# A change to a kernel

A Trainium2 kernel in raw Bass for eight cores. Each change is traced through the code before it is run; then its result is given, and at the end why.

## The inputs

From the reference program:

~~~python
kernel_name = 'mk_vit_tower_d1_tok_img256_r4_15c676'
~~~

The reference program's inputs, by name, type and shape, before any split over the cores:

~~~text
x: float32 [32, 64, 64, 64]
L0_tok_ln_q_w: float32 [64]
L0_tok_ln_q_b: float32 [64]
L0_tok_Wq: float32 [64, 64]
L0_tok_ln_kv_w: float32 [64]
L0_tok_ln_kv_b: float32 [64]
L0_tok_Wkv: float32 [128, 64]
L0_tok_proj_w: float32 [64, 64]
L0_tok_proj_b: float32 [64]
L0_attn_f_in_proj_w: float32 [256, 64]
L0_attn_f_in_proj_b: float32 [256]
L0_attn_f_x_proj_w: float32 [384, 128]
L0_attn_f_x_proj_b: float32 [384]
L0_attn_f_dt_bias: float32 [128]
L0_attn_f_A_log: float32 [128, 16]
L0_attn_f_D_skip: float32 [128]
L0_attn_f_out_proj_w: float32 [64, 128]
L0_attn_f_out_proj_b: float32 [64]
L0_attn_b_in_proj_w: float32 [256, 64]
L0_attn_b_in_proj_b: float32 [256]
L0_attn_b_x_proj_w: float32 [384, 128]
L0_attn_b_x_proj_b: float32 [384]
L0_attn_b_dt_bias: float32 [128]
L0_attn_b_A_log: float32 [128, 16]
L0_attn_b_D_skip: float32 [128]
L0_attn_b_out_proj_w: float32 [64, 128]
L0_attn_b_out_proj_b: float32 [64]
L0_attn_norm_w: float32 [64]
L0_attn_norm_b: float32 [64]
L0_attn_conv_w: float32 [64, 1, 3]
L0_attn_conv_b: float32 [64]
L0_ffn_gate_w: float32 [64, 16]
L0_ffn_gate_b: float32 [16]
L0_ffn_w1: float32 [16, 64, 128]
L0_ffn_w2: float32 [16, 64, 128]
L0_ffn_w3: float32 [16, 128, 64]
~~~

## The kernel

This version passes the check below. Parts that the changes do not touch are left out, as marked.

~~~python
from contextlib import contextmanager
import concourse.bass as bass
from concourse import mybir
F32 = mybir.dt.float32
F16 = mybir.dt.float16
BF16 = mybir.dt.bfloat16
ALU = mybir.AluOpType
ACT = mybir.ActivationFunctionType
AX = mybir.AxisListType
CORES = 8
BATCH, C, SIDE, STRIDE, HEADS = 32 // CORES, 64, 64, 4, 8
T = (SIDE // STRIDE) ** 2
N = STRIDE * STRIDE
PIX = N * T
HALVES = 2
STEPS = BATCH // HALVES
COLS = STEPS * T
DI, SN = 128, 16
SP = DI // HEADS
EXPERTS, HID = 16, 128
EPS = 1e-5
BANK = 512
CH = 2 * BANK
KCH = PIX // CH
RUNS = [("f", 0), ("f", 1), ("b", 0), ("b", 1)]
WIDE = HALVES * T
LANDINGS, DECAYS, STATES, HIDDENS, ACTS = 8, 8, 16, 4, 4
PAIRS = N // 2
PIECES = [(k, 2) for k in range(0, N - 2, 2)] + [(N - 2, 1), (N - 1, 1)]
PICKS = HALVES * T // 128
PE_AT = [
    {"skip": 0, "xi": 0, "dtp": 1, "b": 2, "c": 2},
    {"skip": 1, "out": 0, "variance": 0, "xi": 1, "dtp": 2, "b": 3, "c": 3},
    {"skip": 1, "out": 0, "variance": 0, "xi": 1, "dtp": 2, "b": 3, "c": 3},
    {"skip": 1, "out": 0, "centre": 1, "variance": 1, "gate": 2, "turn": 4},
]
ACT_AT = [
# ... lines 38 to 62 stand in the diff
         ("lnq_w", 1), ("lnq_b", 1), ("lnkv_w", 1), ("lnkv_b", 1), ("proj_b", 1)]
for _d in "fb":
    PARTS += [(_d + "_win", 512), (_d + "_wx", 384), (_d + "_wo", 128 if _d == "f" else 64), (_d + "_alog", 16), (_d + "_bxi", 1),
              (_d + "_bz", 1), (_d + "_bdt", 1), (_d + "_dtb", 1), (_d + "_bB", 1), (_d + "_bC", 1),
              (_d + "_skip", 128), (_d + "_bo", 1)]
PARTS += [("norm_w", 1), ("norm_b", 1), ("conv_w", 3), ("conv_b", 1), ("gate", 32), ("gate_b", 16), ("rank", 16)]
AT, _n = {}, 0
for _name, _w in PARTS:
    AT[_name] = (_n, _w)
    _n += _w
PACKED = _n
EARLY = AT["f_win"][0]
class Core:
    def __init__(self, nc):
        self.nc = nc
        self.sems = {}
        self.weights_in = nc.alloc_semaphore("weights_in")
        self.out_written = nc.alloc_semaphore("out_written")
        self.pack = nc.alloc_sbuf_tensor("pack", [128, PACKED], F32)
        self.bsel = nc.alloc_sbuf_tensor("bsel", [128, 4 * 128], F16)
        self.rsel = nc.alloc_sbuf_tensor("rsel", [96, 4 * 128], BF16)
        self.psel = nc.alloc_sbuf_tensor("psel", [128, 4 * 128], BF16)
# ... lines 85 to 87 left out
        self.cols = nc.alloc_sbuf_tensor("cols", [128, 16], F32)
        self.neg_a = nc.alloc_sbuf_tensor("neg_a", [128, 2 * SP], F32)
        self.h = nc.alloc_sbuf_tensor("h", [128, COLS], F32)
        self.x = nc.alloc_sbuf_tensor("x_norm", [128, COLS], F32)
        self.wo_centred = nc.alloc_sbuf_tensor("wo_centred", [128, C], F32)
        self.w_raw = nc.alloc_sbuf_tensor("w_raw", [128, 2 * EXPERTS * HID], F32)
        self.ident = nc.alloc_sbuf_tensor("ident", [128, 128], F32)
        self.w3 = nc.alloc_sbuf_tensor("w3", [128, EXPERTS * C], F32)
        self.arena_words = 39200
        self.arena = nc.alloc_sbuf_tensor("arena", [128, self.arena_words], F32)
        self.psum = nc.alloc_psum_tensor("psum", [128, 8 * BANK], F32)
        self.used = 0
    def p(self, name, i=0, w=None):
        at, width = AT[name]
# ... lines 102 to 107 left out
    def stage(self):
        self.used, self.sems = 0, {}
# ... lines 110 to 113 left out
    def take(self, words, dtype=F32):
        at, self.used = self.used, self.used + words
        assert self.used <= self.arena_words, self.used
        view = self.arena[:, at:at + words]
        return view if dtype == F32 else view.bitcast(dtype)
    def bank(self, b, n=1):
        return self.psum[:, b * BANK:(b + n) * BANK]
def attention_and_tower(core, xin, params, bsel, rsel, psel, weights, out):
    nc, p, S = core.nc, core.p, core.sem
    xt = [core.take(PIX) for _ in range(STEPS)]
    scaled = core.take(3 * 128)
    xsq = core.take(PIX)
    kq = core.take(PIX)
    mean_t = core.take(8 * T)
    v = [core.take(PIX) for _ in range(STEPS)]
    rf, rf_sq, q_musq, q_rstd, q, av_sum = (core.take(T) for _ in range(6))
    musq = core.take(CH)
    rstd = [core.take(CH) for _ in range(2)]
    prob = [core.take(CH) for _ in range(STEPS)]
    gain = core.take(CH)
    hi = core.take(CH // 2, F16)
    prob16 = core.take(CH // 2, F16)
    top, den, rden = (core.take(TQ) for _ in range(3))
    slot = [core.bank(0, 2), core.bank(2, 2)]
    rows = core.bank(4, 2)
    small = core.bank(6)
    qb = core.bank(7)
    folds, fold_cols, late_folds = core.bank(4), core.bank(5), qb[:, T:]
    fold_out = small[:, 0:1]
    core.used = 0
    t = Tower(core)
    tower_sem = lambda name: core.sem("tower_" + name)
    q_bias, o_bias = core.cols[:, 0:1], core.cols[:, 2:3]
# ... lines 147 to 158 left out
        at = slot_uses.index((kind, s, c)) - 2
        return None if at < 0 else (S(slot_freed[slot_uses[at][0]]), KCH * slot_uses[at][1] + slot_uses[at][2] + 1)
    def chunk(c):
        return slice(c * CH, (c + 1) * CH)
    with nc.Block() as block:
        @block.sync
        def _(sp):
            def load_pixels(s):
                for c in range(KCH):
                    sp.dma_start(xt[s][:, chunk(c)], xin[s][:, chunk(c)]).then_inc(S(f"x_in{s}_{c}"), 16)
# ... lines 169 to 175 left out
            for kept, source in zip((core.w_raw, core.ident, core.w3), weights):
                sp.dma_start(kept[:, :], source).then_inc(core.weights_in, 16)
            tower_sync(sp, core, t, tower_sem, out)
        @block.gpsimd
        def _(pool):
            def mean(s, par):
                for c in range(KCH):
                    pool.wait_ge(S(f"x_in{s}_{c}"), 16)
                pool.wait_ge(S("rf_sum"), s)
                x = xt[par]
                pool.tensor_tensor(mean_t, x[:, 0:8 * T], x[:, 8 * T:16 * T], ALU.add).then_inc(S("mean_part"), 1)
                for i, n in enumerate((4, 2)):
                    pool.wait_ge(S("mean_part"), 3 * s + i - 2)
                    pool.tensor_tensor(mean_t[:, 0:n * T], mean_t[:, 0:n * T], mean_t[:, n * T:2 * n * T], ALU.add)\
# ... lines 190 to 193 left out
                pool.tensor_tensor(rf, mean_t[:, 0:T], mean_t[:, T:2 * T], ALU.add).then_inc(S("rf_sum"), 1)
            def weigh_prob(s):
                pool.wait_ge(S("s_exp"), s + 1)
                pool.tensor_tensor(gain, prob[s], rstd[s], ALU.mult).then_inc(S("gain"), 1)
                pool.wait_ge(S("gain"), s + 1)
                pool.wait_ge(S("inv_den"), s + 1)
                pool.tensor_tensor(by_n(prob[s]), by_n(gain), bcast_n(rden, N), ALU.mult).then_inc(S("prob"), 1)
            def halve_early(s, c):
                pool.wait_ge(S("av"), KCH * s + c + 1)
                early = by_n(v[s])[:, :, c * TQ:(c + 1) * TQ]
                pool.tensor_tensor(early[:, 0:8], early[:, 0:8], early[:, 8:16], ALU.add).then_inc(S("av_half"), 1)
# ... lines 205 to 210 left out
            pool.memset(by_seq(t.decay)[:, :, 0:1], 0.0).then_inc(tower_sem("starts"), 1)
# ... lines 212 to 215 left out
        def _(act):
            def pre_x(s, c):
                if s > 0 and c == 0:
                    act.wait_ge(S("sum_x2"), s)
                act.wait_ge(S(f"x_in{s}_{c}"), 16)
                act.activation(xsq[:, chunk(c)], xt[s][:, chunk(c)], ACT.Square).then_inc(S("x_sq"), 1)
            def pre_rf(s):
                act.wait_ge(S("rf_sum"), s + 1)
                act.activation(rf_sq, rf, ACT.Square, scale=1.0 / N).then_inc(S("rf_sq"), 1)
# ... lines 225 to 228 left out
            def pre_q_square(s):
                act.wait_ge(S("q_stats"), s + 1)
                act.activation(q_musq, small[:, 0:T], ACT.Square, scale=1.0 / N).then_inc(S("q_musq"), 1)
            def pre_q_rstd(s):
# ... lines 233 to 235 left out
                act.activation(q_rstd, q_rstd, ACT.Exp, scale=-0.5).then_inc(S("q_rstd"), 1)
            def pre_x_square(s):
# ... lines 238 to 240 left out
                act.activation(musq, rows, ACT.Square).then_inc(S("x_musq"), 1)
            def pre_x_rstd(s, par):
# ... lines 243 to 245 left out
                act.activation(rstd[par], rstd[par], ACT.Exp, scale=-0.5).then_inc(S("x_rstd"), 1)
            def v_out(s, c):
                act.wait_ge(S("v_mm"), KCH * s + c + 1)
                act.activation(v[s][:, c * CH:(c + 1) * CH], slot_of("v", s, c), ACT.Copy).then_inc(S("v_out"), 1)
# ... lines 250 to 252 left out
            def prob_high(s):
# ... lines 254 to 256 left out
                act.activation(hi, prob[s], ACT.Copy).then_inc(S("prob_hi"), 1)
# ... lines 258 to 290 left out
            act.activation(core.neg_a[:, SP:2 * SP], p("b_alog"), ACT.Exp).then_inc(S("a_exp"), 1)
# ... lines 292 to 309 left out
        def _(dve):
            def mean_first(c):
# ... lines 312 to 316 left out
                dve.tensor_tensor(mean_t[:, 0:CH], xt[0][:, chunk(0)] if c == 1 else mean_t[:, 0:CH],
                                  xt[0][:, chunk(c)], ALU.add).then_inc(S("mean_first"), 1)
            def mean_last():
# ... lines 320 to 323 left out
                dve.tensor_tensor(rf, mean_t[:, 0:T], mean_t[:, T:2 * T], ALU.add).then_inc(S("rf_sum"), 1)
            def scale_weights():
# ... lines 326 to 328 left out
                dve.tensor_scalar(scaled[:, 256:384], p("wv"), p("lnkv_w"), None, ALU.mult).then_inc(S("fold_scaled"), 1)
            def fold():
# ... lines 331 to 335 left out
                dve.tensor_scalar(core.cols[:, 0:1], fold_cols[:, 0:1], C ** -0.5, None, ALU.mult).then_inc(S("folded"), 1)
            def fold_out_bias():
                dve.wait_ge(S("bias_o_mm"), 1)
                dve.tensor_tensor(core.cols[:, 2:3], fold_out, p("proj_b"), ALU.add).then_inc(S("bias_o"), 1)
            def fold_late():
# ... lines 341 to 350 left out
                dve.tensor_scalar(core.neg_a[:, :], core.neg_a[:, :], -1.0, None, ALU.mult).then_inc(S("folded"), 1)
            def pre_q_var(s):
                dve.wait_ge(S("q_musq"), s + 1)
                dve.tensor_tensor(q_rstd, small[:, T:2 * T], q_musq, ALU.subtract).then_inc(S("q_var"), 1)
            def pre_q(s):
                dve.wait_ge(S("q_rstd"), s + 1)
                dve.wait_ge(S("q_mm"), s + 1)
                dve.tensor_tensor(qb[:, 0:T], qb[:, 0:T], q_rstd, ALU.mult).then_inc(S("q_scaled"), 1)
            def pre_x(s, par):
                dve.wait_ge(S("sum_x2"), s + 1)
                dve.wait_ge(S("x_musq"), s + 1)
                dve.tensor_tensor(rstd[par], rows, musq, ALU.subtract).then_inc(S("x_var"), 1)
# ... lines 363 to 371 left out
            def split_prob(s):
# ... lines 373 to 375 left out
                dve.scalar_tensor_tensor(prob16, hi, p("dup"), prob[s], ALU.mult, ALU.add).then_inc(S("prob16"), 1)
            def weigh_v(s, c):
# ... lines 378 to 381 left out
                dve.tensor_tensor(quarter, by_n(slot_of("p", s, c)), quarter, ALU.mult).then_inc(S("av"), 1)
# ... lines 383 to 389 left out
            def halve_first(s):
                dve.wait_ge(S("av"), KCH * (s + 1))
                late = by_n(v[s])[:, :, EARLY_HALVES[s] * TQ:T]
                dve.tensor_tensor(late[:, 0:8], late[:, 0:8], late[:, 8:16], ALU.add).then_inc(S("av_part"), 1)
                dve.wait_ge(S("av_half"), sum(EARLY_HALVES[0:s + 1]))
            def finish(s):
                dve.wait_ge(S("o_mm"), s + 1)
                dve.wait_ge(S("h_base"), s + 1)
                cols = core.h[:, bass.ds(s * T, T)]
                dve.tensor_tensor(cols, qb[:, T:2 * T], cols, ALU.add).then_inc(S("h_out"), 1)
            def scale_scores(s):
                dve.wait_ge(S("scores"), s + 1)
                dve.wait_ge(S("x_rstd"), s + 1)
                dve.tensor_tensor(prob[s], rows, rstd[s], ALU.mult).then_inc(S("s_scaled"), 1)
# ... lines 404 to 406 left out
            def centre_scores(s):
                dve.wait_ge(S("s_max"), s + 1)
                dve.tensor_tensor(by_n(prob[s]), by_n(prob[s]), bcast_n(top, N), ALU.subtract).then_inc(S("s_centred"), 1)
            def sum_exp(s):
                dve.wait_ge(S("s_exp"), s + 1)
                dve.tensor_reduce(den, prob[s].rearrange("p (n t) -> p t n", n=N), AX.X, ALU.add).then_inc(S("s_den"), 1)
# ... lines 413 to 477 left out
        def _(pe):
            def quarters(weights, source):
                for half in range(2):
                    for g in range(4):
                        view = by_n(source)[:, half * 8:half * 8 + 8, g * TQ:(g + 1) * TQ]
                        mm = pe.matmul(rows[32 * g:32 * g + 32, half * BANK:(half + 1) * BANK], weights, view,
                                       start=True, stop=True)
                return mm
# ... lines 486 to 492 left out
            def fold_out_bias():
                pe.wait_ge(S("q_var"), 1)
                pe.matmul(fold_out, p("proj"), core.cols[:, 1:2], start=True, stop=True).then_inc(S("bias_o_mm"), 1)
            def fold_late():
# ... lines 497 to 500 left out
                for i, at in ((1, 0), (2, 256)):
                    mm = pe.matmul(late_folds[:, C + i:C + i + 1], p("b_win", at, 128), p("norm_b"), start=True, stop=True)
                mm.then_inc(S("late_fold_mm"), 1)
# ... lines 504 to 514 left out
            def pre_sum(s, par):
                pe.wait_ge(S("folded"), 1)
                for c in range(KCH):
                    pe.wait_ge(S(f"x_in{s}_{c}"), 16)
# ... lines 519 to 525 left out
            def project(weights, source, dst):
                for b in range(2):
                    mm = pe.matmul(dst[:, b * BANK:(b + 1) * BANK], weights, source[:, b * BANK:(b + 1) * BANK],
                                   start=True, stop=True)
                return mm
            def project_k(s, c):
                pe.wait_ge(S(f"x_in{s}_{c}"), 16)
                pe.wait_ge(*slot_before("k", s, c))
                project(core.wk[:, :], xt[s][:, chunk(c)], slot_of("k", s, c)).then_inc(S("k_mm"), 1)
            def project_v(s, c):
                if s == 0 and c == 0:
                    pe.wait_ge(S("folded"), 1)
                if s == 0:
                    pe.wait_ge(S(f"x_in{s}_{c}"), 16)
# ... lines 540 to 590 left out
            project_v(1, 3)
            tower_first(3)
            tower_first(4)
            spread_prob(1, 0)
            spread_prob(1, 1)
            tower_first(5)
            spread_prob(1, 2)
            spread_prob(1, 3)
            tower_first(6)
            finish(1)
            tower_rest()
# ... lines 602 to 609 stand in the diff
        self.soft, self.dt, self.dx, self.rest = (take(WIDE) for _ in range(4))
# ... lines 611 to 624 stand in the diff
        self.turned = [take(T) for _ in range(2)]
        self.act_h = [take(WIDE) for _ in range(ACTS)]
        self.hidden = [take(WIDE) for _ in range(HIDDENS)]
        self.dx_bank = core.bank(0, 4)
        self.dt_rows = [core.nc.dram_tensor(f"dt_rows{r}", (DI, WIDE), F32).ap() for r in range(len(RUNS))]
        self.y_bank = [core.bank(b) for b in (4, 5)]
        self.low_bank = core.bank(6)
# ... lines 632 to 640 stand in the diff
            return bank[:, 0:T], bank[:, T:2 * T]
        return self.low_bank[:, 0:T], self.high_bank[:, 0:T]
    def out_bank(self, r):
        return self.y_bank[1] if r == 3 else self.low_bank
    def route_banks(self, j):
        bank = self.y_bank[j]
        return bank[:, 0:PICKS * EXPERTS], bank[0:HALVES * EXPERTS, T:2 * T]
    def route_tiles(self, j):
        w = PICKS * EXPERTS
        bank = self.y_bank[j]
        score, key, sent = (bank[:, w * i:w * (i + 1)] for i in (1, 2, 3))
        top, weight, ratio = (bank[:, 3 * T // 2 + PICKS * i:3 * T // 2 + PICKS * (i + 1)] for i in range(3))
        return score, key, sent, top, weight, ratio
def half(view, j):
    return view[:, j * T:(j + 1) * T]
def wide(view, n, w):
    at = n * WIDE % view.shape[-1]
    return view[:, at:at + w * WIDE]
def by_seq(view):
    return view.rearrange("p (s t) -> p s t", t=T)
def tower_tensor(pe, core, t, S):
    p, x, h = core.p, core.x[:, :], core.h[:, :]
    def centre(i):
        j = i % 2
        if i < 2:
            pe.wait_ge(core.sem("h_out"), j + 1)
# ... lines 667 to 670 left out
        pe.matmul(t.norm_banks(i)[0], p("center"), half(h, j), start=True, stop=True).then_inc(S("centred"), 1)
    def variance(i):
# ... lines 673 to 675 left out
        pe.matmul(t.norm_banks(i)[1], p("mean"), t.square[i % 2], start=True, stop=True).then_inc(S("variance"), 1)
    def project_in(r, name):
        d, j = RUNS[r]
        pe.wait_ge(S("x_ready"), r + 1)
        if r == 1:
            pe.wait_ge(S("c_out"), 1)
        at, bank = {"xi": (0, t.low_bank), "z": (256, t.z_bank[r])}[name]
        for q in range(HALVES):
            mm = pe.matmul(bank[:, q * T:(q + 1) * T], p(d + "_win", at + 128 * q, 128), half(x, j), start=True, stop=True)
        mm.then_inc(S(f"{name}_mm"), 1)
    def project_xi(r, name):
        d, _ = RUNS[r]
        i, bank, freed = {"dtp": (0, t.low_bank, "xi"), "b": (1, t.b_bank[r], "z" if r else "xi"), "c": (2, t.low_bank, "dt_relu")}[name]
        pe.wait_ge(S(freed), r + 1)
        pe.matmul(bank, p(d + "_wx", 128 * i, 128), t.xi[r % 2], start=True, stop=True).then_inc(S(f"{name}_mm"), 1)
    def spread_dx(r, i):
        for k in (2 * i, 2 * i + 1):
            n = SP * r + k
# ... lines 694 to 697 left out
                pe.wait_ge(core.sem("av"), KCH * STEPS)
            if k == 4:
                pe.wait_ge(S("dx_rows"), 48 * (r + 1))
            if n >= 4:
                pe.wait_ge(S("scan"), n - 3)
            if k < 4:
                for part in range(3):
                    mm = pe.matmul(wide(t.dx_bank, n, 1), core.psel[:, 128 * k:128 * k + 128], t.parts[part],
                                   start=(part == 0), stop=(part == 2))
                mm.then_inc(S("dx_mm"), 1)
                continue
            pe.matmul(wide(t.dx_bank, n, 1), core.rsel[:, 128 * j:128 * j + 128],
                      t.rows[r % 2][0:96, m * WIDE:(m + 1) * WIDE], start=True, stop=True).then_inc(S("dx_mm"), 1)
    def skip(r):
        d, _ = RUNS[r]
# ... lines 713 to 716 left out
        if r >= 2:
            pe.wait_ge(S("gated"), r - 1)
        pe.matmul(t.y_bank[r % 2], p(d + "_skip"), t.xi[r % 2], start=True, stop=False)
    def sum_states(r, j, first=0, last=3):
        quad = 4 * r + j
        pe.wait_ge(S("ch"), SP * r + 4 * j + last + 1)
        for m in range(first, last + 1):
            mm = pe.matmul(t.y_bank[r % 2][32 * m:32 * m + 32, :], p("ysel", 32 * j, 32),
                           wide(t.state, 4 * quad + m, 1), start=False, stop=(j == 3))
        if last == 3:
            mm.then_inc(S("y_mm"), 1)
    def project_out(r):
        d, j = RUNS[r]
        pe.wait_ge(S("gated"), r + 1)
        if r < 3:
            pe.wait_ge(S("c_out"), min(r + 2, 4))
        weights = core.wo_centred[:, :] if d == "f" else p("b_wo")
        for q in range(HALVES):
            mm = pe.matmul(t.out_bank(r)[64 * q:64 * q + 64, 0:T], weights, t.gate[:, q * T:(q + 1) * T],
                           start=True, stop=True)
        mm.then_inc(S("centred" if d == "f" else "o_mm"), 1)
    def gate_logits(j):
        pe.wait_ge(S("x_ready"), 5 + j)
        for i in range(T // 128):
            mm = pe.matmul(t.route_banks(j)[0][:, 32 * i:32 * i + 32], x[:, j * T + 128 * i:j * T + 128 * i + 128],
# ... lines 742 to 747 stand in the diff
        mm.then_inc(S("turned"), 1)
# ... lines 749 to 766 stand in the diff
        if e == 0:
            pe.wait_ge(S("turned_out"), j + 1)
        for q in range(HALVES):
            mm = pe.matmul(t.y_bank[j][64 * q:64 * q + 64, 0:T], core.w3[:, 64 * e:64 * e + 64],
                           t.hidden[n % HIDDENS][:, q * T:(q + 1) * T], start=(e == 0), stop=(e == EXPERTS - 1))
        mm.then_inc(S("expert_mm"), 1)
    def first(k):
        if k == 0:
            centre(0)
        if k == 1:
            variance(0)
        if k == 2:
            project_in(0, "xi")
# ... lines 780 to 788 left out
    def rest():
        project_in(0, "z")
        centre(1)
        variance(1)
        for r in range(4):
# ... lines 794 to 798 left out
            for k in range(PAIRS):
# ... lines 800 to 807 left out
                if k == at.get("out"):
                    project_out(r - 1)
                if k == at.get("centre"):
                    centre(4)
                if k == at.get("variance"):
                    variance(r + 1)
                if k == at.get("gate"):
                    gate_logits(0)
                if k == at.get("turn"):
                    turn_dispatch(0)
                if k == at.get("xi"):
                    project_in(r + 1, "xi")
                    project_in(r + 1, "z")
                for name in ("dtp", "b", "c"):
                    if k == at.get(name):
                        project_xi(r + 1, name)
        for e in range(EXPERTS):
            expert_in(0, e)
            if e == PE_LAST["states"]:
                sum_states(3, 3, 0, 1)
                sum_states(3, 3, 2, 2)
            if e == PE_LAST["states"] + 1:
# ... lines 830 to 832 left out
            if e == PE_LAST["out"]:
                project_out(3)
            if e == PE_LAST["centre"]:
                centre(5)
            if e == PE_LAST["variance"]:
                variance(5)
            if e == PE_LAST["gate"]:
                gate_logits(1)
            if e == PE_LAST["turn"]:
                turn_dispatch(1)
        for e in range(EXPERTS):
            expert_in(1, e)
            expert_out(EXPERTS + e - LAG)
        for n in range(2 * EXPERTS - LAG, 2 * EXPERTS):
            expert_out(n)
    return first, rest
def tower_chain(engine, t, S):
    def add_dt(r):
        engine.wait_ge(S("dt_ln"), r + 1)
        engine.wait_ge(S("dt_relu"), r + 1)
        engine.tensor_tensor(t.dt, t.dt, t.soft, ALU.add).then_inc(S("dt"), 1)
    def times_xi(r):
        engine.wait_ge(S("dt"), r + 1)
        engine.wait_ge(S("xi"), r + 1)
        if r >= 1:
            engine.wait_ge(S("dx_part"), 3 * r)
        engine.tensor_tensor(t.dx, t.dt, t.xi[r % 2], ALU.mult).then_inc(S("dx"), 1)
    def part_rest(r):
        engine.wait_ge(S("dx_part"), 3 * r + 1)
        engine.tensor_tensor(t.rest, t.dx, t.parts[0], ALU.subtract).then_inc(S("dx_rest"), 1)
    def part_low(r):
        engine.wait_ge(S("dx_part"), 3 * r + 2)
        engine.tensor_tensor(t.parts[2], t.rest, t.parts[1], ALU.subtract).then_inc(S("dx_part"), 1)
    return add_dt, times_xi, part_rest, part_low
def tower_scalar(act, core, t, S):
    p, x = core.p, core.x[:, :]
    def square(i):
        act.wait_ge(S("centred"), i + 1)
        if i >= 2:
            act.wait_ge(S("variance"), i - 1)
        bias = core.cols[:, 5:6] if i in (2, 3) else 0.0
        act.activation(t.square[i % 2], t.norm_banks(i)[0], ACT.Square, bias=bias).then_inc(S("squares"), 1)
    def inverse_root(i):
        act.wait_ge(S("variance"), i + 1)
        if i >= 2:
            act.wait_ge(S("x_ready"), i - 1)
        act.activation(t.rstd[i % 2], t.norm_banks(i)[1], ACT.Ln, bias=EPS).then_inc(S("rstd_ln"), 1)
        act.wait_ge(S("rstd_ln"), i + 1)
        act.activation(t.rstd[i % 2], t.rstd[i % 2], ACT.Exp, scale=-0.5).then_inc(S("rstd"), 1)
    def silu_xi(r):
        d, _ = RUNS[r]
# ... lines 884 to 887 left out
        act.activation(t.xi[r % 2], t.low_bank, ACT.Silu, bias=p("f_bxi") if d == "f" else core.cols[:, 6:7])\
           .then_inc(S("xi"), 1)
    def silu_z(r):
        d, _ = RUNS[r]
        act.wait_ge(S("z_mm"), r + 1)
        if r >= 2:
            act.wait_ge(S("gated"), r - 1)
        act.activation(t.zs[r % 2], t.z_bank[r], ACT.Silu, bias=p("f_bz") if d == "f" else core.cols[:, 7:8])\
           .then_inc(S("z"), 1)
    def softplus(r):
        b_dt = core.cols[:, 3:4] if RUNS[r][0] == "f" else core.cols[:, 4:5]
# ... lines 899 to 907 left out
        act.activation(t.soft, t.soft, ACT.Exp, scale=-1.0).then_inc(S("dt_exp"), 1)
        act.wait_ge(S("dt_exp"), r + 1)
        act.activation(t.soft, t.soft, ACT.Ln, bias=1.0).then_inc(S("dt_ln"), 1)
    def plain(r, name, out, bank):
        d, _ = RUNS[r]
# ... lines 913 to 915 left out
        act.activation(out, bank, ACT.Identity, bias=p(f"{d}_b{name.upper()}")).then_inc(S(f"{name}_out"), 1)
    def part_high(r):
        act.wait_ge(S("dx"), r + 1)
        if r >= 1:
            act.wait_ge(S("dx_rows"), 48 * r)
            act.wait_ge(S("dx_mm"), SP * (r - 1) + 4)
        act.activation(t.parts[0], t.dx, ACT.Copy).then_inc(S("dx_part"), 1)
    def part_middle(r):
        act.wait_ge(S("dx_rest"), r + 1)
        act.activation(t.parts[1], t.rest, ACT.Copy).then_inc(S("dx_part"), 1)
    def decay(r, i):
        for k in (2 * i, 2 * i + 1):
            n = SP * r + k
            if k % 2 == 0:
                act.wait_ge(S(f"dt_in{n % LANDINGS}"), 16 * (n // LANDINGS + 1))
            if n >= DECAYS:
                act.wait_ge(S("scan"), n - DECAYS + 1)
            if n == 0:
                act.wait_ge(S("starts"), 1)
            at = SP * (r // 2) + 4 * (k % 4) + k // 4
            act.activation(by_seq(wide(t.decay, n, 1))[:, :, 1:T], by_seq(wide(t.landing, n, 1))[:, :, 1:T], ACT.Exp,
                           scale=core.neg_a[:, at:at + 1]).then_inc(S("decay"), 1)
    def gelu():
        act.preload_act_table_set("gelu_and_others")
# ... lines 940 to 953 stand in the diff
    def dispatch_out(j):
# ... lines 955 to 973 stand in the diff
        if k == 1:
            inverse_root(0)
        if k == 2:
            act.preload_act_table_set("silu_and_others")
            silu_xi(0)
            act.preload_act_table_set("natural_log_exp_and_others")
        if k == 3:
            softplus(0)
        if k == 4:
            plain(0, "b", t.bm[0], t.b_bank[0])
            part_high(0)
            plain(0, "c", t.cm[0], t.low_bank)
            part_middle(0)
    def rest():
        for r in range(4):
            for k in range(PAIRS):
                decay(r, k)
                at = ACT_AT[r]
                if k == at.get("square"):
                    square(r + 1)
                if k == at.get("root"):
                    inverse_root(r + 1)
                if k == at.get("silu"):
                    act.preload_act_table_set("silu_and_others")
                    if r == 0:
                        silu_z(0)
                    silu_xi(r + 1)
                    silu_z(r + 1)
                    act.preload_act_table_set("natural_log_exp_and_others")
                if k == at.get("softplus"):
# ... lines 1004 to 1016 stand in the diff
            if e == ACT_LAST["square"]:
                square(5)
            if e == ACT_LAST["root"]:
# ... lines 1020 to 1027 stand in the diff
                dispatch_out(1)
        for e in range(EXPERTS):
            silu_hidden(EXPERTS + e)
    return first, rest
def tower_gpsimd(pool, core, t, S):
    add_dt, times_xi, part_rest, part_low = tower_chain(pool, t, S)
    def times_c(r, k, w):
        n = SP * r + k
        pool.wait_ge(S("scan"), n + w)
        if k == 0:
# ... lines 1038 to 1047 stand in the diff
    def weigh_act(n):
        pair = n // 2
        if n % EXPERTS == 0:
            pool.wait_ge(S("d_first"), 16 * (n // EXPERTS + 1))
        else:
            pool.wait_ge(S(f"d_in{pair % 4}"), 16 * (pair // 4 + 1))
        pool.wait_ge(S("h1_act"), n + 1)
        part = t.act_h[n % ACTS]
        pool.tensor_tensor(part, part, wide(t.landing, n, 1), ALU.mult).then_inc(S("act_d"), 1)
    for r in range(4):
        at = POOL_AT[r]
        for i, (k, w) in enumerate(PIECES):
            times_c(r, k, w)
            if i == at.get("dt"):
                add_dt(r + 1)
                times_xi(r + 1)
            if i == at.get("rest"):
                part_rest(r + 1)
            if i == at.get("low"):
# ... lines 1067 to 1074 stand in the diff
    add_dt, times_xi, part_rest, part_low = tower_chain(dve, t, S)
    p, x, h = core.p, core.x[:, :], core.h[:, :]
    def scale(i):
        dve.wait_ge(S("rstd"), i + 1)
        j = i % 2
        out, bias = half(x, j), 0.0
        if i in (2, 3):
            out, bias = half(x, j)[:, ::-1], core.cols[:, 5:6]
        dve.scalar_tensor_tensor(out, t.norm_banks(i)[0], bias, t.rstd[i % 2], ALU.add, ALU.mult)\
           .then_inc(S("x_ready"), 1)
    def inject(r, i):
        n = SP * r + 2 * i
# ... lines 1087 to 1089 left out
        pair = wide(t.dx_bank, n, 2).rearrange("p (k c) -> p k c", c=WIDE)
        dve.tensor_tensor(pair, pair, t.bm[r % 2].unsqueeze(1).to_broadcast([128, 2, WIDE]), ALU.mult).then_inc(S("inject"), 2)
    def scan(r, k, w):
        n = SP * r + k
        dve.wait_ge(S("decay"), n + w)
        dve.wait_ge(S("inject"), n + w)
        if n >= STATES and n % 4 == 0:
            dve.wait_ge(S("y_mm"), (n - STATES) // 4 + 1)
        dve.tensor_tensor_scan(wide(t.state, n, w), wide(t.decay, n, w), wide(t.dx_bank, n, w), 0.0, ALU.mult, ALU.add)\
           .then_inc(S("scan"), w)
    def gated(r):
# ... lines 1101 to 1104 left out
        dve.tensor_tensor(t.gate, t.y_bank[r % 2], t.zs[r % 2], ALU.mult).then_inc(S("gated"), 1)
    def convolve():
        dve.wait_ge(S("x_ready"), 2)
        dve.tensor_scalar(t.conv, x, p("conv_w", 1, 1), None, ALU.mult).then_inc(S("conv"), 1)
        dve.wait_ge(S("conv"), 1)
        after, before = by_seq(t.conv)[:, :, 1:T], by_seq(t.conv)[:, :, 0:T - 1]
        dve.scalar_tensor_tensor(after, by_seq(x)[:, :, 0:T - 1], p("conv_w", 0, 1), after, ALU.mult, ALU.add)\
           .then_inc(S("conv"), 1)
        dve.wait_ge(S("conv"), 2)
        dve.scalar_tensor_tensor(before, by_seq(x)[:, :, 1:T], p("conv_w", 2, 1), before, ALU.mult, ALU.add)\
           .then_inc(S("conv"), 1)
    def add_backward(r):
        j = r - 2
        dve.wait_ge(S("o_mm"), j + 1)
# ... lines 1119 to 1131 stand in the diff
    def mark(instruction):
        picks[0] += 1
        instruction.then_inc(S("route"), 1)
    def rows(view):
        return view.rearrange("p (w e) -> p w e", e=EXPERTS)
    def spread(view):
        return view.unsqueeze(2).to_broadcast([128, PICKS, EXPERTS])
    def const(view):
        return view.unsqueeze(1).to_broadcast([128, PICKS, EXPERTS])
    def logits(j):
        dve.wait_ge(S("logits_mm"), j + 1)
        mark(dve.tensor_tensor(rows(t.route_tiles(j)[0]), rows(t.route_banks(j)[0]), const(p("gate_b")), ALU.add))
    def pick_top(j, best, hot):
        score, key = t.route_tiles(j)[0:2]
        after()
        mark(dve.tensor_reduce(best, rows(score), AX.X, ALU.max))
        after()
        mark(dve.tensor_tensor(rows(key), rows(score), spread(best), ALU.is_equal))
        after()
        mark(dve.tensor_tensor(rows(key), rows(key), const(p("rank")), ALU.mult))
        after()
        mark(dve.tensor_reduce(t.pick, rows(key), AX.X, ALU.max))
        after()
        mark(dve.tensor_tensor(rows(hot), rows(key), spread(t.pick), ALU.is_equal))
    def pick_first(j):
        score, _, _, top, _, _ = t.route_tiles(j)
        pick_top(j, t.top, t.first)
        mark(dve.tensor_reduce(top, rows(score), AX.X, ALU.max))
    def pick_second(j):
        score, _, _, top, _, _ = t.route_tiles(j)
        after()
        mark(dve.scalar_tensor_tensor(score, t.first, -3e38, score, ALU.mult, ALU.add))
        pick_top(j, t.second_top, t.second)
        after()
        dve.tensor_tensor(t.gap, t.second_top, top, ALU.subtract).then_inc(S("gap"), 1)
    def weigh(j):
        _, _, sent, _, weight, ratio = t.route_tiles(j)
        dve.wait_ge(S("ratio"), j + 1)
        mark(dve.tensor_scalar(weight, t.gap, -0.5, 0.5, ALU.mult, ALU.add))
        mark(dve.tensor_scalar(ratio, t.gap, 0.5, 0.5, ALU.mult, ALU.add))
        after()
        mark(dve.tensor_tensor(rows(sent), rows(t.first), spread(weight), ALU.mult))
        after()
        mark(dve.tensor_tensor(rows(t.second), rows(t.second), spread(ratio), ALU.mult))
    def sum_dispatch(j):
        sent = t.route_tiles(j)[2]
        after()
        if j:
# ... lines 1180 to 1190 stand in the diff
    def first(k):
        if k == 0:
            scale(0)
        if k == 1:
            add_dt(0)
            times_xi(0)
        if k == 2:
            part_rest(0)
        if k == 3:
            part_low(0)
        if k == 4:
            inject(0, 0)
    def rest():
        for r in range(4):
            at = DVE_AT[r]
            for k in range(PAIRS):
                if r > 0 or k > 0:
                    inject(r, k)
                if k == at.get("gated"):
                    gated(r - 1)
                if k == at.get("scale"):
                    scale(r + 1)
                if k == at.get("conv"):
                    convolve()
                if k == at.get("second"):
                    pick_second(0)
                for piece, w in PIECES:
                    if piece // 2 == k:
                        scan(r, piece, w)
                if k == at.get("add"):
                    add_backward(2)
                if k == at.get("logits"):
                    logits(0)
                    pick_first(0)
# ... lines 1225 to 1232 stand in the diff
            if e == DVE_LAST["add"]:
                add_backward(3)
            if e == DVE_LAST["scale"]:
                scale(5)
            if e == DVE_LAST["logits"]:
                logits(1)
                pick_first(1)
            if e == DVE_LAST["second"]:
                pick_second(1)
# ... lines 1242 to 1249 stand in the diff
            if e == LAG + 1:
                add_experts(0)
        add_experts(1)
    return first, rest
def tower_sync(sp, core, t, S, out):
    def save_dt(r):
        sp.wait_ge(S("dt"), r + 1)
        sp.dma_start(t.dt_rows[r], t.dt).then_inc(S("dt_saved"), 16)
    def land_dt(r, i):
        n = SP * r + 2 * i
        j, m = divmod(2 * i, 4)
# ... lines 1261 to 1264 left out
        heads = t.dt_rows[r][32 * j:32 * j + 32, :].rearrange("(h m) c -> h (m c)", m=4)[:, m * WIDE:(m + 2) * WIDE]
        sp.dma_start(wide(t.landing, n, 2), heads.unsqueeze(0).to_broadcast([SN, HEADS, 2 * WIDE]))\
          .then_inc(S(f"dt_in{n % LANDINGS}"), 16)
    def stack_dx(r):
        if r >= 2:
            sp.wait_ge(S("dx_mm"), SP * (r - 1))
        for i in range(3):
            sp.wait_ge(S("dx_part"), 3 * r + i + 1)
            sp.dma_start(t.rows[r % 2][32 * i:32 * i + 32, :].rearrange("r (m c) -> r m c", m=4), t.parts[i])\
# ... lines 1274 to 1281 left out
    def save_d(j):
        sp.wait_ge(S("turned_out"), j + 1)
        sp.dma_start(t.d_rows[j].rearrange("e (q t) -> q e t", q=HALVES), t.turned[j][0:HALVES * EXPERTS, :])\
          .then_inc(S("d_saved"), 16)
    def land_d(j, i):
        pair = EXPERTS // 2 * j + i
        if i == 0:
            sp.wait_ge(S("d_saved"), 16 * (j + 1))
        if pair == 0:
            sp.wait_ge(S("decay"), SP * 4)
        if pair >= 4:
            sp.wait_ge(S("act_d"), 2 * (pair - 4) + 2)
        if i == 0:
            for e, landed in ((0, "d_first"), (1, f"d_in{pair % 4}")):
                sp.dma_start(wide(t.landing, 2 * pair + e, 1), t.d_rows[j][e:e + 1, :].to_broadcast([128, WIDE]))\
# ... lines 1297 to 1300 left out
        sp.dma_start(wide(t.landing, 2 * pair, 2), flat.unsqueeze(0).to_broadcast([128, 2 * WIDE]))\
          .then_inc(S(f"d_in{pair % 4}"), 16)
    for j in range(2):
        save_d(j)
        for i in range(EXPERTS // 2):
            land_d(j, i)
    for j in range(2):
        sp.wait_ge(S("y_added"), j + 1)
        sp.dma_start(half(out, j), half(core.h[:, :], j)).then_inc(core.out_written, 16)
    sp.wait_ge(core.out_written, 32)
def program(nc, xin, params, bsel, rsel, psel, ident, wmoe, w3, out):
    core = Core(nc)
    with core.stage():
        attention_and_tower(core, xin, params, bsel, rsel, psel, (wmoe, ident, w3), out)
def kernel(**inputs):
# ... lines 1316 to 1318 left out
    I = {k: np.asarray(v) for k, v in inputs.items()}
# ... lines 1320 to 1341 left out
    def ph(w):
        return w.reshape((HEADS, SP) + w.shape[1:]).swapaxes(0, 1).reshape((DI,) + w.shape[1:])
# ... lines 1344 to 1355 left out
    for d in "fb":
        a = {k[len("L0_attn_f_"):]: v for k, v in I.items() if k.startswith(f"L0_attn_{d}_")}
# ... lines 1358 to 1361 left out
        rows = np.concatenate([xd(xp[:DI]), nh(xp[DI:2 * DI]), nh(xp[2 * DI:])])
        pieces |= {d + "_win": np.concatenate([top(xi_w), bottom(xi_w), top(z_w), bottom(z_w)], 1),
                   d + "_wx": xd(rows.T), d + "_wo": np.concatenate([ph(a["out_proj_w"].T).T] * 2) if d == "f" else ph(a["out_proj_w"].T),
                   d + "_alog": a["A_log"].reshape(HEADS, SP, SN).transpose(2, 0, 1).reshape(SN * HEADS, SP),
# ... lines 1366 to 1369 left out
    conv = I["L0_attn_conv_w"].reshape(C, 3)
    pieces |= {"norm_w": both(I["L0_attn_norm_w"]), "norm_b": both(I["L0_attn_norm_b"]),
               "conv_w": np.concatenate([conv, conv]), "conv_b": both(I["L0_attn_conv_b"]),
               "gate": diag(I["L0_ffn_gate_w"]), "gate_b": np.tile(I["L0_ffn_gate_b"].reshape(1, -1), (128, 1)),
               "rank": np.tile(np.arange(EXPERTS, 0, -1).astype(f32).reshape(1, -1), (128, 1))}
    params = np.concatenate([pieces[name] for name, _ in PARTS], 1).astype(f32)
    x = I["x"].reshape(CORES, HALVES, STEPS, C, T // 16, STRIDE, 16, STRIDE)
# ... lines 1377 to 1393 left out
~~~

## The check

Each version is built for the chip and then run in the instruction-level simulator with its race detector on. The run must end, and the outputs must be finite and agree with the reference within bounds. A version can fail by a data race, a semaphore race, a deadlock, NaN or inf, wrong values, a read of memory that it has not written, or a refusal by the build. The simulator fills memory that was never written with NaN and refuses most reads of bytes that still belong to an earlier tile.

## Change 1, to the kernel above

~~~diff
--- before.py
+++ after.py
@@ -38,25 +38,25 @@
     {"square": 1, "root": 1, "silu": 2, "softplus": 3, "parts": 5},
     {"square": 3, "root": 3, "silu": 3, "softplus": 4, "parts": 6},
     {"square": 3, "root": 3, "silu": 3, "softplus": 4, "parts": 6},
-    {"high_weights": (0, 1, 2, 3), "square": 4, "root": 4},
+    {"square": 4, "root": 4},
 ]
 DVE_AT = [
     {"scale": 1, "conv": 2},
     {"gated": 1, "scale": 2},
     {"gated": 1, "scale": 2},
-    {"gated": 1, "add": 1, "scale": 3, "logits": 3, "second": 4, "weights": 4, "tokens": 5},
+    {"gated": 1, "add": 1, "scale": 3, "logits": 3, "second": 4, "weights": 4},
 ]
 POOL_AT = [
     {"dt": 2, "rest": 3, "low": 4},
     {"dt": 2, "rest": 3, "low": 4, "conv": 0},
     {"dt": 2, "rest": 3, "low": 4},
-    {"low_weights": (0, 1, 2, 3)},
+    {},
 ]
-PE_LAST = {"states": 0, "out": 1, "centre": 2, "variance": 3, "gate": 5, "turn": 9}
-ACT_LAST = {"square": 2, "root": 3, "tokens": 6, "ratio": 7, "dispatch": 9}
+PE_LAST = {"states": 1, "out": 2, "centre": 3, "variance": 3, "gate": 5, "turn": 9}
+ACT_LAST = {"square": 2, "root": 3, "ratio": 7, "dispatch": 9}
 LAG = 3
 EARLY_HALVES = (3, 2)
-DVE_LAST = {"gated": 0, "add": 1, "scale": 4, "logits": 4, "second": 5, "weights": 7, "tokens": 9}
+DVE_LAST = {"gated": 0, "add": 1, "scale": 4, "logits": 4, "second": 5, "weights": 7}
 TQ = T // 4
 PARTS = [("mean", 128), ("sum_c", 32), ("sum_d", 32), ("center", 128), ("ysel", 128), ("dup", 1),
          ("wq", 128), ("wk", 128), ("wv", 128), ("proj", 128),
@@ -602,8 +602,10 @@
 class Tower:
     def __init__(self, core):
         take = core.take
-        self.w_high, self.w_low = (take(EXPERTS * HID, F16) for _ in range(2))
         self.landing = take(LANDINGS * WIDE)
+        later = [take(WIDE) for _ in range(4)]
+        later_rows = take(4 * WIDE // 2, BF16)
+        self.conv, self.gate = take(COLS), take(WIDE)
         self.square = [take(T) for _ in range(2)]
         self.rstd = [take(T) for _ in range(2)]
         self.xi, self.zs, self.bm, self.cm = ([take(WIDE)] for _ in range(4))
@@ -611,14 +613,10 @@
         self.parts = [take(WIDE // 2, BF16) for _ in range(3)]
         self.rows = [take(4 * WIDE // 2, BF16)]
         self.decay = take(DECAYS * WIDE)
-        for pair in (self.xi, self.zs, self.bm, self.cm):
-            pair.append(take(WIDE))
-        self.rows.append(take(4 * WIDE // 2, BF16))
-        self.conv = take(COLS)
-        self.gate = take(WIDE)
+        for pair, tile in zip((self.xi, self.zs, self.bm, self.cm), later):
+            pair.append(tile)
+        self.rows.append(later_rows)
         self.state = take(STATES * WIDE)
-        self.x16_high = take(T // 2, F16)
-        self.tokens = [take(WIDE // 2, F16) for _ in range(2)]
         self.first, self.second = (take(PICKS * EXPERTS) for _ in range(2))
         self.top, self.pick, self.second_top, self.gap = (take(PICKS) for _ in range(4))
         self.dispatch = take(PICKS * EXPERTS)
@@ -632,9 +630,10 @@
         self.high_bank = core.bank(7)
         self.z_bank = [self.y_bank[1]] + [self.high_bank] * 3
         self.b_bank = [self.y_bank[0]] + [self.high_bank] * 3
-        self.h1_bank = [core.bank(b) for b in (0, 1)]
-        self.h2_bank = [core.bank(b) for b in (2, 3, 6, 7)]
+        self.h_bank = [core.bank(b, 2) for b in (0, 6, 2)]
         self.d_rows = [core.nc.dram_tensor(f"d_rows{j}", (EXPERTS, WIDE), F32).ap() for j in range(2)]
+    def h_banks(self, n):
+        return self.h_bank[n % 3].rearrange("p (q c) -> p q c", c=BANK)
     def norm_banks(self, i):
         if i in (0, 1, 5):
             bank = {0: self.y_bank[0], 1: self.high_bank, 5: self.y_bank[1]}[i]
@@ -742,6 +741,8 @@
                            p("gate"), start=True, stop=True)
         mm.then_inc(S("logits_mm"), 1)
     def turn_dispatch(j):
+        if j == 0:
+            pe.wait_ge(core.weights_in, 48)
         pe.wait_ge(S("dispatch"), j + 1)
         for i in range(T // 128):
             mm = pe.transpose(t.route_banks(j)[1][:, 128 * i:128 * i + 128], t.dispatch[:, 32 * i:32 * i + 32], core.ident[:, :])
@@ -749,18 +750,20 @@
     def expert_in(j, e):
         n = EXPERTS * j + e
         if e == 0:
-            pe.wait_ge(S("tokens"), 3 * j + 3)
+            pe.wait_ge(S("x_ready"), 5 + j)
         if n == 0:
-            pe.wait_ge(S("w_split"), len(POOL_AT[3]["low_weights"]))
-            pe.wait_ge(S("scan"), SP * 4 - 2)
-        for which, bank, name, used in ((0, t.h1_bank, "h1_mm", "h1_act"), (1, t.h2_bank, "h2_mm", "hidden")):
+            pe.wait_ge(core.weights_in, 48)
+        if n in (0, 2):
+            pe.wait_ge(S("scan"), SP * 4 - 2 + n)
+        if n >= 3:
+            pe.wait_ge(S("hidden"), n - 2)
+        for which in (0, 1):
             at = (which * EXPERTS + e) * HID
-            if n == 0 and which == 1:
-                pe.wait_ge(S("scan"), SP * 4)
-            if n >= len(bank):
-                pe.wait_ge(S(used), n - len(bank) + 1)
-            pe.matmul(bank[n % len(bank)], t.w_high[:, at:at + HID], t.tokens[j], start=True, stop=False)
-            pe.matmul(bank[n % len(bank)], t.w_low[:, at:at + HID], t.tokens[j], start=False, stop=True).then_inc(S(name), 1)
+            for q in range(HALVES):
+                side = slice(64 * q, 64 * q + 64)
+                mm = pe.matmul(t.h_banks(n)[:, q, which * T:(which + 1) * T], core.w_raw[side, at:at + HID],
+                               x[side, j * T:(j + 1) * T], start=True, stop=True)
+        mm.then_inc(S("h_mm"), 1)
     def expert_out(n):
         j, e = divmod(n, EXPERTS)
         pe.wait_ge(S("hidden"), n + 1)
@@ -940,14 +943,6 @@
         act.wait_ge(S("conv"), 3)
         act.activation(t.conv, t.conv, ACT.Gelu, bias=p("conv_b")).then_inc(S("conv_gelu"), 1)
         act.preload_act_table_set("natural_log_exp_and_others")
-    def tokens_high(j):
-        act.wait_ge(S("x_ready"), 5 + j)
-        if j:
-            act.wait_ge(S("tokens"), 3)
-        act.activation(t.x16_high, half(x, j), ACT.Copy).then_inc(S("x16_high"), 1)
-        for q in range(HALVES):
-            act.activation(t.tokens[j][0:64, q * T:(q + 1) * T], x[64 * q:64 * q + 64, j * T:(j + 1) * T], ACT.Copy)\
-               .then_inc(S("tokens"), 1)
     def ratio_tanh(j):
         act.wait_ge(S("gap"), j + 1)
         act.activation(t.gap, t.gap, ACT.Tanh, scale=0.5).then_inc(S("ratio"), 1)
@@ -955,19 +950,15 @@
         act.wait_ge(S("turned"), j + 1)
         act.activation(t.turned[j][0:HALVES * EXPERTS, :], t.route_banks(j)[1], ACT.Copy).then_inc(S("turned_out"), 1)
     def silu_hidden(n):
-        act.wait_ge(S("h1_mm"), n + 1)
+        act.wait_ge(S("h_mm"), n + 1)
         if n >= ACTS:
             act.wait_ge(S("hidden"), n - ACTS + 1)
-        act.activation(t.act_h[n % ACTS], t.h1_bank[n % 2], ACT.Silu).then_inc(S("h1_act"), 1)
+        act.activation(by_seq(t.act_h[n % ACTS]), t.h_banks(n)[:, :, 0:T], ACT.Silu).then_inc(S("h1_act"), 1)
     def split(r):
         plain(r, "b", t.bm[r % 2], t.b_bank[r])
         part_high(r)
         plain(r, "c", t.cm[r % 2], t.low_bank)
         part_middle(r)
-    def high_weights(i, n):
-        cols = slice(i * 2 * EXPERTS * HID // n, (i + 1) * 2 * EXPERTS * HID // n)
-        act.wait_ge(core.weights_in, 48)
-        act.activation(t.w_high[:, cols], core.w_raw[:, cols], ACT.Copy).then_inc(S("w_high"), 1)
     def first(k):
         if k == 0:
             square(0)
@@ -1004,13 +995,10 @@
                     softplus(r + 1)
                 if k == at.get("parts"):
                     split(r + 1)
-                if k in at.get("high_weights", ()):
-                    high_weights(k, len(at["high_weights"]))
             if r == 0:
                 gelu()
         act.preload_act_table_set("silu_and_others")
         ratio_tanh(0)
-        tokens_high(0)
         dispatch_out(0)
         for e in range(EXPERTS):
             silu_hidden(e)
@@ -1020,8 +1008,6 @@
                 act.preload_act_table_set("natural_log_exp_and_others")
                 inverse_root(5)
                 act.preload_act_table_set("silu_and_others")
-            if e == ACT_LAST["tokens"]:
-                tokens_high(1)
             if e == ACT_LAST["ratio"]:
                 ratio_tanh(1)
             if e == ACT_LAST["dispatch"]:
@@ -1038,10 +1024,6 @@
             pool.wait_ge(S("c_out"), r + 1)
         part = wide(t.state, n, w).rearrange("p (k c) -> p k c", c=WIDE)
         pool.tensor_tensor(part, part, t.cm[r % 2].unsqueeze(1).to_broadcast([128, w, WIDE]), ALU.mult).then_inc(S("ch"), w)
-    def low_weights(i, n):
-        cols = slice(i * 2 * EXPERTS * HID // n, (i + 1) * 2 * EXPERTS * HID // n)
-        pool.wait_ge(S("w_high"), i + 1)
-        pool.tensor_tensor(t.w_low[:, cols], core.w_raw[:, cols], t.w_high[:, cols], ALU.subtract).then_inc(S("w_split"), 1)
     def add_conv():
         pool.wait_ge(S("conv_gelu"), 1)
         pool.tensor_tensor(core.h[:, :], core.h[:, :], t.conv, ALU.add).then_inc(S("conv_added"), 1)
@@ -1067,8 +1049,6 @@
                 part_low(r + 1)
             if i == at.get("conv"):
                 add_conv()
-            if i in at.get("low_weights", ()):
-                low_weights(i, len(at["low_weights"]))
     for n in range(2 * EXPERTS):
         weigh_act(n)
 def tower_vector(dve, core, t, S):
@@ -1119,13 +1099,6 @@
         dve.wait_ge(S("conv_added"), 1)
         dve.scalar_tensor_tensor(half(h, j), t.out_bank(r)[:, 0:T][:, ::-1], p("b_bo"), half(h, j), ALU.add, ALU.add)\
            .then_inc(S("h_out"), 1)
-    def tokens_low(j):
-        dve.wait_ge(S("x16_high"), j + 1)
-        for q in range(HALVES):
-            rows = slice(64 * q, 64 * q + 64)
-            low = dve.tensor_tensor(t.tokens[j][64:128, q * T:(q + 1) * T], x[rows, j * T:(j + 1) * T],
-                                    t.x16_high[rows, :], ALU.subtract)
-        low.then_inc(S("tokens"), 1)
     picks = [0]
     def after():
         dve.wait_ge(S("route"), picks[0])
@@ -1180,11 +1153,12 @@
             dve.wait_ge(S("turned"), j)
         dve.tensor_tensor(t.dispatch, sent, t.second, ALU.add).then_inc(S("dispatch"), 1)
     def gate_hidden(n):
-        dve.wait_ge(S("h2_mm"), n + 1)
+        dve.wait_ge(S("h_mm"), n + 1)
         dve.wait_ge(S("act_d"), n + 1)
         if n >= HIDDENS:
             dve.wait_ge(S("expert_mm"), n - HIDDENS + 1)
-        dve.tensor_tensor(t.hidden[n % HIDDENS], t.h2_bank[n % 4], t.act_h[n % ACTS], ALU.mult).then_inc(S("hidden"), 1)
+        dve.tensor_tensor(by_seq(t.hidden[n % HIDDENS]), t.h_banks(n)[:, :, T:2 * T], by_seq(t.act_h[n % ACTS]), ALU.mult)\
+           .then_inc(S("hidden"), 1)
     def add_experts(j):
         dve.wait_ge(S("expert_mm"), EXPERTS * (j + 1))
         dve.tensor_tensor(half(h, j), t.y_bank[j][:, 0:T], half(h, j), ALU.add).then_inc(S("y_added"), 1)
@@ -1225,8 +1199,6 @@
                 if k == at.get("weights"):
                     weigh(0)
                     sum_dispatch(0)
-                if k == at.get("tokens"):
-                    tokens_low(0)
         for e in range(EXPERTS):
             if e == DVE_LAST["gated"]:
                 gated(3)
@@ -1242,8 +1214,6 @@
             if e == DVE_LAST["weights"]:
                 weigh(1)
                 sum_dispatch(1)
-            if e == DVE_LAST["tokens"]:
-                tokens_low(1)
             gate_hidden(e)
         for e in range(EXPERTS):
             gate_hidden(EXPERTS + e)
~~~

### Trace

1. Diff, in order.
- Placement tables: the split-weight and token entries go. `PE_LAST` becomes states 1, out 2, centre 3, variance 3.
- `Tower.__init__`: `w_high`, `w_low`, `x16_high`, `tokens` go. `landing` goes to arena word 0. The second pair tiles, second `rows`, `conv` and `gate` move below `square`, and `state` moves down.
- PSUM: `h_bank` is banks (0,1), (6,7), (2,3), indexed by n%3.
- `turn_dispatch(0)`: new `weights_in` wait.
- `expert_in`: four fp32 K=64 matmuls, one `h_mm`, new waits.
- ACT, Pool and DVE: split and token helpers go. `silu_hidden` and `gate_hidden` read two banks.

2. Sizes: T=256, WIDE=512, BANK=512, SP=16. New arena words: landing 0–4096, later 4096–6144, later_rows 6144–7168, conv to 7680, gate to 8192. The old order was 4096 words of f16 weights plus 4096 of landing, so `square` starts at 8192 in both. Square through decay keep their places (decay ends at 19200). State is now 19200–27392, and the small tiles, turned, act_h and hidden end near 31700, below 39200. Space is not a problem.

3. Does the moved landing overwrite live attention data? `xt[0]` is 0–4096 and `xt[1]` 4096–8192. Landing is written by SP only after `save_dt` waits on `dt`. That needs `dt_ln` and `dt_relu`, whose source is PE's dtp matmul in tower step 3 or so. PE issues `project_v(1, 3)` before `tower_first(3)`, and matmuls complete in program order. Squares of `xt[0]` are earlier on the ACT FIFO, and the means feed `rf_sum` long before. The landing write comes after the visible reads of `xt[0]`.

4. Second pair tiles, conv and gate now lie in `xt[1]`. `silu_xi(1)` follows `xi_mm` of r=1, which PE issues in `rest`, after `project_v(1, 3)`. `convolve` waits `x_ready` 2, which needs `centre(1)`, also in `rest`. `gated(0)` is later still. These are ordered.

5. State now overlaps v[0] (18816–22912), v[1] (22912–27008) and the start of the rf tiles. The first scan is in DVE's `rest`. PE runs `finish(1)` before `tower_rest()`, and DVE's `finish` waits `o_mm` 2. Pool's `halve_early` is joined by the `av_half` wait. DVE's top-level list is unprinted, but `scale(1)`, itself before all scans past k=1, depends on `h_out` 2. For scan n=0 and 1 the overlap is 19200–20224, in v[0], consumed by `o_mm` 1. Old state began at 23296, inside v[1], so the new one touches v[1] only at n=7, later than before.

6. Expert banks, n=0: banks 0 and 1. dx banks go by n%4, so scans 60 and 61 use 0 and 1. `scan >= 62` is met by piece (12,2), closing those. For n=2, banks 2 and 3 need scans 62 and 63, and the wait is 62+2=64.

7. n=1 uses banks 6 and 7 with no wait of its own. Is a norm or output reader left there? `norm_banks(4)` is low and high. `inverse_root(4)` reads high before `scale(4)`, which reads low, and `x_ready` 5 is `scale(4)`'s increment; `expert_in(0,0)` waits for it on the same queue. `out_bank(3)` and `norm_banks(5)` are `y_bank[1]`, bank 5. No user of 6 or 7 remains.

8. Reuse: n=3 waits hidden 1, n=16 hidden 14, n=31 hidden 29, so tile n-3 is gated. `gate_hidden` waits `act_d`, which waits `h1_act`, so the SiLU read is covered too. DVE and ACT touch the same bank pair only in that order, which excludes a collision.

9. Matmul form: q=0 reads partitions 0–63 and writes the first bank, q=1 reads 64–127 and writes the second, for both weights. The Trainium skill's PSUM page forbids two row tiles in one bank at once; here each row tile keeps its own bank. `which=1` uses start=True in the bank of `which=0`. It clears written bits over the bank but leaves data, and the h1 result needs no further accumulation. Output is 256 columns inside one bank.

10. Values: the old `w_high`/`w_low` times tokens had high parts in rows 0–63 and low parts in 64–127, which gives the right product only if `w_raw` repeats its weights in both halves. So `w_raw[64:128]` is valid for q=1. Column index `(which*16+e)*128` is unchanged, token columns match the old q layout, and fp32 adds no precision loss.

11. Consumers: `h_banks(n)[:, :, 0:T]` is [128,2,256], as is `by_seq(act_h)`. `gate_hidden` has one PSUM input and one SBUF input. Reading several PSUM banks in one instruction is allowed on this chip.

12. Removed waits. Weights: PE now waits 48 itself (three DMAs of 16) before the identity and before experts. Tokens: replaced by `x_ready` 5+j. `scale(5)` writes x's half 1 while j=0 reads half 0; nothing later rewrites half 0.

13. Deadlock, last phase. PE e=0..2 needs no hidden value. At e=1 and 2 `sum_states` finishes `y_mm`, DVE's `gated(3)` at e=0 proceeds, and PE `project_out(3)` at e=2 follows. DVE `add_backward(3)` at its e=1 needs that `o_mm`, which PE reaches without hidden 2. PE e=3: `expert_in` needs hidden 1, given after `gated(3)`. Then come centre and variance in one trip; ACT `square(5)` follows `silu_hidden(2)`, needing `h_mm` 3 only. It does not close a cycle.

14. ACT e=3 `inverse_root(5)` follows, then DVE e=4 `scale(5)` with hidden 4. DVE `logits(1)` needs PE e=5, whose waits are hidden 3 and `x_ready` 6, the latter given by that `scale(5)`. DVE e=7 `weigh(1)` has hidden 7; ACT e=7 needs `h_mm` 8, so hidden 5. PE e=9 needs hidden 7, then dispatch 2: reached.

15. r=3, k=4: `weigh(0)` waits ACT's tanh after all decays. Decay 63 needs scan 56; DVE has 58 there. The new `weights_in` wait depends on DMAs SP issues before the tower.

16. Weighing: the riskiest new access is `expert_in` n=1 into banks 6 and 7 with only an inherited wait; `pe.wait_ge(S("x_ready"), 5 + j)` closes it. The remaining doubt is attention buffers reused through unprinted lines, and the builder's handling of K=64 at partition 64. Forecast: the version passes.

Verdict before the run: it passes the check (chance of passing: 86 in 100).

### Result

The version passed the check.

## Why change 1 passed

A near version failed with a data race:

~~~text
RaceCondition: Single-core race (core 0)
READ(arena) without proper synchronization with prior op WRITE(arena) which is Pool instruction #17, but this READ is only synchronized with Pool instructions through #16.
Prior Instruction I-243 :  PL Memset wait:S[h_out]>=1 out=[dt.float32@arena_set+19200:[[39200, 128], [256, 16]]] mode=Const constant=0  update:S[tower_starts]++1
Current Instruction I-1094 : DVE TensorTensor wait:S[a_mm]>=7 out=[dt.float32@arena_set+23040:[[39200, 128], [256, 16], [1, 64]]] in=[dt.float32@psum_set:[[4096, 128], [1, 1024]], dt.float32@arena_set+23040:[[39200, 128], [256, 16], [1, 64]]] op=AluOpType.mult  update:S[av]++1
~~~

From that version to this one (the hunks that bear on the fault; 5 others are left out):

~~~diff
--- before.py
+++ after.py
@@ -604,5 +604,7 @@
         take = core.take
         self.landing = take(LANDINGS * WIDE)
-        self.state = take(STATES * WIDE)
+        later = [take(WIDE) for _ in range(4)]
+        later_rows = take(4 * WIDE // 2, BF16)
+        self.conv, self.gate = take(COLS), take(WIDE)
         self.square = [take(T) for _ in range(2)]
         self.rstd = [take(T) for _ in range(2)]
@@ -612,9 +614,8 @@
         self.rows = [take(4 * WIDE // 2, BF16)]
         self.decay = take(DECAYS * WIDE)
-        for pair in (self.xi, self.zs, self.bm, self.cm):
-            pair.append(take(WIDE))
-        self.rows.append(take(4 * WIDE // 2, BF16))
-        self.conv = take(COLS)
-        self.gate = take(WIDE)
+        for pair, tile in zip((self.xi, self.zs, self.bm, self.cm), later):
+            pair.append(tile)
+        self.rows.append(later_rows)
+        self.state = take(STATES * WIDE)
         self.first, self.second = (take(PICKS * EXPERTS) for _ in range(2))
         self.top, self.pick, self.second_top, self.gap = (take(PICKS) for _ in range(4))
~~~

The change could most easily have broken at Pool's `pool.memset(by_seq(t.decay)[:, :, 0:1], 0.0)`, because it runs early, while attention still works on sequence 1. In the near version the message shows it waiting only on `h_out` >= 1, so it is ordered after sequence 0's output, not after sequence 1's use of `v[1]`.

In the near version `self.state = take(STATES * WIDE)` stood directly after `landing`. That put decay at 4096 + 8192 + 6912 = 19200. The memset's 16 columns then ran from 19200 to 23040. `v[1]` is 22912–27008, so the last column is word 128 of `v[1]`, the start of quarter 2. That is the reported `av` multiply, which waits for `a_mm` >= 7 (s=1, c=2).

Here the later tiles, `conv` and `gate` take 4096 words in place of state's 8192, and state is taken after decay. Decay starts at 15104, as in the passing kernel, and the last memset column is 18944, in `v[0]` (18816–22912). Likely `h_out` 1 covers that column, since `finish(0)` waits `o_mm` 1. The other columns lie in `kq` and `mean_t`, whose last uses are partly in left-out lines.

The rule, from the message and code: where a tile overlaid on attention buffers has an early write, each word that this write touches must have its last attention use covered by that write's wait, an earlier wait on the same queue or an explicit drain. Words that are first written later need only the waits up to the later write.

The trace in hindsight. Step 2 decided it, with "Square through decay keep their places (decay ends at 19200)". The step never followed the early `starts` memset into that range, so the main hazard was closed by placement alone, and step 16 called banks 6 and 7 the riskiest access.

Step 2 is false in one number: "end near 31700" should be 27392 + 128 + 16 + 64 + 512 + 2048 + 2048 = 32208, still below 39200.

Steps 3, 5 and 13 rested on left-out lines of the queues, and step 10 inferred the repeated weights from the old product. The simulator pass settles, for the checker, the reuse of attention buffers and the build's acceptance of K=64 at partition 64. Neither was run on a chip.

To carry over. When tiles are reordered in an arena that overlays an earlier phase's buffers, recompute the address of every tile that has an early write, such as an initial memset, and check the waits up to that write against the last use of each buffer it lands in.
